# A change to a kernel

A Trainium2 kernel in Tile for eight cores. Each change is traced through the code before it is run; then its result is given, and at the end why.

## The inputs

From the reference program:

~~~python
kernel_name = 'mk_decoder_postln_d1_seqx_r4_445c36'
~~~

The reference program's inputs, by name, type and shape, before any split over the cores:

~~~text
x: bfloat16 [4, 512, 512]
ctx_1024: bfloat16 [4, 512, 256]
L0_attn_log_decay: bfloat16 [16]
L0_attn_Wq: bfloat16 [512, 512]
L0_attn_Wk: bfloat16 [512, 512]
L0_attn_Wv: bfloat16 [512, 512]
L0_attn_Wo: bfloat16 [512, 512]
L0_attn_Wg1: bfloat16 [512, 32]
L0_attn_Wg2: bfloat16 [32, 512]
L0_attn_norm_w: bfloat16 [512]
L0_xattn_Wq: bfloat16 [128, 256]
L0_xattn_bq: bfloat16 [128]
L0_xattn_Wk: bfloat16 [128, 256]
L0_xattn_bk: bfloat16 [128]
L0_ffn_gate_w: bfloat16 [512, 1536]
L0_ffn_up_w: bfloat16 [512, 1536]
L0_ffn_down_w: bfloat16 [1536, 512]
L0_ffn_gate_scale: bfloat16 [1536]
L0_ffn_up_scale: bfloat16 [1536]
L0_ffn_down_scale: bfloat16 [512]
~~~

## The kernel

This version passes the check below.

~~~python
import numpy as np
from concourse import bass, mybir
BF = mybir.dt.bfloat16
F32 = mybir.dt.float32
I16 = mybir.dt.int16
ACT = mybir.ActivationFunctionType
ALU = mybir.AluOpType
AX = mybir.AxisListType
ET = mybir.EngineType
GROUPS = [list(range(8))]
EPS = 1e-5
def input_shard_spec():
    b = ("core_a", "core_b")
    return {
        "x": (b, "hbm", None),
        "ctx_1024": (b, None, None),
        "L0_ffn_gate_w": (b, "hbm"),
        "L0_ffn_up_w": (b, "hbm"),
        "L0_ffn_down_w": (b, "hbm"),
        "L0_ffn_down_scale": ("hbm",),
        "L0_ffn_gate_scale": ("hbm",),
        "L0_ffn_up_scale": (b,),
    }
def _constants():
    p = np.arange(128)
    hm = ((p[:, None] // 32) == np.arange(4)[None, :]).astype(np.float32)
    c = np.zeros((128, 168), np.float32)
    c[:, 0:4] = hm / 128.0
    c[:, 32:36] = hm
    c[:, 37] = 1.0
    c[:, 40:168] = 0.5 * ((p[:, None] % 32) == (p[None, :] // 32))
    return c
def kernel(tc, ins, outs):
    nc = tc.nc
    out = outs[0]
    import ml_dtypes
    cb_np = _constants()
    cb_dram = nc.inline_tensor(cb_np.astype(ml_dtypes.bfloat16), name="consts_bf")
    with tc.sbuf_pool(name="sb", bufs=1) as sb, tc.sbuf_pool(name="wk", bufs=3) as wk, tc.psum_pool(
        name="ps", bufs=7
    ) as psp, tc.psum_pool(name="pw", bufs=1) as pwp:
        W1 = [sb.tile([128, 8, 768], BF, name=f"W1{i}") for i in range(2)]
        W2 = sb.tile([128, 8, 768], BF, name="W2")
        rS = sb.tile([128, 8, 128], BF, name="rS")
        every = [sb.tile([128, 8, 256], BF, name=f"every{j}") for j in range(4)]
        with tc.collective(
            replica_groups=GROUPS, shared_outs=[rS[:], W1[0][:], W1[1][:], W2[:], *[e[:] for e in every]], sems=8
        ) as cc, tc.manual_schedule(engines={ET.PE, ET.Activation, ET.DVE, ET.Pool}):
            _body(tc, ins, out, sb, wk, psp, pwp, cc, W1, W2, rS, every, cb_dram)
def _body(tc, ins, out, sb, wk, psp, pwp, cc, W1, W2, rS, every, cb_dram):
    nc = tc.nc
    sp, act, pool, dve, pe = nc.sync, nc.scalar, nc.gpsimd, nc.vector, nc.tensor
    def ps(shape, dt=F32):
        return psp.tile(shape, dt, tag="ps", name="ps")
    def bcast(dst, src, k):
        inc = cc.remote_dma_broadcast_einops(dst[:], src, remote_sem=cc.sems[k], repeat="R p f -> S p R f")
        cc.wait_inc(cc.sems[k], inc, acquire=[dst[:]])
    def t_(shape, name, dt=BF):
        return sb.tile(shape, dt, name=name)
    ctx = t_([128, 4, 256], "ctx")
    xwq = t_([128, 256], "xwq")
    xwk = t_([128, 256], "xwk")
    bq = t_([128, 1], "bq")
    bk = t_([128, 1], "bk")
    cb = t_([128, 168], "cb")
    xa = t_([128, 2, 512], "xa")
    wq = t_([128, 4, 512], "wq")
    wkk = t_([128, 4, 512], "wkk")
    wv = t_([128, 4, 512], "wv")
    wo = t_([128, 4, 512], "wo")
    wg1 = t_([128, 4, 32], "wg1")
    wg2 = t_([32, 512], "wg2")
    nw = t_([128, 128], "nw")
    ldb = t_([128, 16], "ldb")
    fw1 = t_([128, 1536], "fw1")
    fw2 = t_([128, 3, 256], "fw2")
    us = t_([128, 3], "us")
    us32 = t_([128, 3], "us32", F32)
    gs = t_([128, 768], "gs")
    qg = t_([128, 768], "qg")
    fs2 = t_([128, 256], "fs2")
    def kt(w):
        return w[:, :].rearrange("(k p) e -> p k e", p=128)
    ld = ins["L0_attn_log_decay"]
    sp.dma_start(out=xa[:], in_=ins["x"][0].rearrange("(t p) d -> p t d", p=128))
    act.dma_start(out=ldb[:], in_=ld[None, :].broadcast_to([128, 16]))
    act.preload_act_table_set("natural_log_exp_and_others")
    sp.dma_start(out=wkk[:, 0:2, :], in_=kt(ins["L0_attn_Wk"])[:, 0:2, :])
    sp.dma_start(out=wkk[:, 2:4, :], in_=kt(ins["L0_attn_Wk"])[:, 2:4, :])
    sp.dma_start(out=cb[:], in_=cb_dram[:, :])
    sp.dma_start(out=wg1[:], in_=kt(ins["L0_attn_Wg1"]))
    sp.dma_start(out=wv[:], in_=kt(ins["L0_attn_Wv"]))
    sp.dma_start(out=wg2[:], in_=ins["L0_attn_Wg2"][:, :])
    sp.dma_start(out=wq[:], in_=kt(ins["L0_attn_Wq"]))
    sp.dma_start(out=ctx[:], in_=ins["ctx_1024"][0].rearrange("(t p) c -> p t c", p=128))
    sp.dma_start(out=xwq[:], in_=ins["L0_xattn_Wq"][:, :])
    sp.dma_start(out=xwk[:], in_=ins["L0_xattn_Wk"][:, :])
    sp.dma_start(out=bq[:], in_=ins["L0_xattn_bq"][:].unsqueeze(1))
    sp.dma_start(out=bk[:], in_=ins["L0_xattn_bk"][:].unsqueeze(1))
    sp.dma_start(out=fw1[:, 0:768], in_=ins["L0_ffn_gate_w"][:, :])
    sp.dma_start(out=gs[:], in_=ins["L0_ffn_gate_scale"][None, :].broadcast_to([128, 768]))
    sp.dma_start(out=fw1[:, 768:1536], in_=ins["L0_ffn_up_w"][:, :])
    sp.dma_start(
        out=nw[:], in_=ins["L0_attn_norm_w"][:].rearrange("(e c) -> e c", e=4).unsqueeze(1).broadcast_to([4, 32, 128])
    )
    sp.dma_start(out=wo[:], in_=kt(ins["L0_attn_Wo"]))
    sp.dma_start(out=fw2[:], in_=ins["L0_ffn_down_w"][:, :].rearrange("(t p) o -> p t o", p=128))
    sp.dma_start(out=us[:], in_=ins["L0_ffn_up_scale"][:].rearrange("(t p) -> p t", p=128))
    sp.dma_start(out=fs2[:], in_=ins["L0_ffn_down_scale"][None, :].broadcast_to([128, 256]))
    ident = t_([128, 128], "ident")
    hmask = cb[:, 32:36]
    wu = t_([128, 512], "wu")
    epsc = t_([128, 1], "epsc", F32)
    ones = t_([128, 1], "ones")
    mhalf = t_([128, 1], "mhalf", F32)
    dve.memset(wu[:], 0.0)
    dve.memset(epsc[:], EPS)
    dve.memset(ones[:], 1.0)
    dve.memset(mhalf[:], -0.5)
    pw = pwp.tile([128, 512], F32, name="pw")
    for _ in range(5):
        pe.matmul(pw[:], lhsT=wu[:, 0:128], rhs=wu[:], start=True, stop=True)
    def warm(n):
        for _ in range(n):
            pe.matmul(pw[:], lhsT=wu[:, 0:128], rhs=wu[:], start=True, stop=True)
    diff = t_([128, 128], "diff", F32)
    kidx = t_([128, 1], "kidx", F32)
    qidx = t_([128, 128], "qidx", F32)
    pool.iota(diff[:], [[1, 128]], base=0, channel_multiplier=-1, allow_small_or_imprecise_dtypes=True)
    dve.tensor_scalar(ident[:], diff[:], 0.0, None, ALU.is_equal)
    dve.tensor_scalar(diff[:], diff[:], 0.0, None, ALU.max)
    pool.iota(kidx[:], [[0, 1]], base=127, channel_multiplier=-1, allow_small_or_imprecise_dtypes=True)
    pool.iota(qidx[:], [[1, 128]], base=1, channel_multiplier=0, allow_small_or_imprecise_dtypes=True)
    dmat = t_([128, 4, 4, 128], "dmat")
    prod = t_([128, 4, 4, 128], "prod", F32)
    ldb32 = t_([128, 16], "ldb32", F32)
    lm = t_([128, 4, 4], "lm", F32)
    ldp32 = t_([128, 4], "ldp32", F32)
    kd = t_([128, 16], "kd", F32)
    cdec = t_([128, 4], "cdec", F32)
    qdec = t_([128, 4, 128], "qdec")
    qprod = t_([128, 4, 128], "qprod", F32)
    def ld_lane():
        dve.tensor_tensor(
            lm[:], ldb32[:].rearrange("p (e h) -> p e h", h=4), hmask.unsqueeze(1).broadcast_to([128, 4, 4]), ALU.mult
        )
        dve.tensor_reduce(ldp32[:], lm[:], AX.X, ALU.add)
    def q_prod(eng):
        eng.tensor_tensor(
            qprod[:], qidx[:].unsqueeze(1).broadcast_to([128, 4, 128]),
            ldp32[:].unsqueeze(2).broadcast_to([128, 4, 128]), ALU.mult,
        )
    ldh = ldb32[:].rearrange("p (e h) -> p h e", h=4)
    def decay_prod(i, eng):
        eng.tensor_tensor(
            prod[:, i, :, :], diff[:].unsqueeze(1).broadcast_to([128, 4, 128]),
            ldh[:, i, :].unsqueeze(2).broadcast_to([128, 4, 128]), ALU.mult,
        )
    def decay_exp(i):
        act.activation(dmat[:, i, :, :], prod[:, i, :, :], ACT.Exp)
    def decay_mask(i):
        pool.affine_select(
            dmat[:, i, :, :], dmat[:, i, :, :], pattern=[[0, 4], [1, 128]], compare_op=ALU.is_ge, fill=0.0, base=0,
            channel_multiplier=-1,
        )
    xT = t_([128, 4, 256], "xT")
    ktok = t_([128, 2, 512], "ktok")
    v = t_([128, 2, 512], "v")
    kd_t = t_([128, 2, 512], "kd_t")
    kT = t_([128, 4, 256], "kT")
    qT = t_([128, 4, 256], "qT")
    def transpose4(src):
        p1 = ps([128, 4, 128], BF)
        for k in range(4):
            pe.transpose(p1[:, k, :], src(k), ident[:])
        return p1
    def evac(eng, dst, src):
        if eng is act:
            act.activation(dst, src, ACT.Copy)
        else:
            dve.tensor_copy(dst, src)
    def square(eng, dst, src):
        if eng is act:
            act.activation(dst, src, ACT.Square)
        else:
            eng.tensor_tensor(dst, src, src, ALU.mult)
    P = {}
    def scores4(j):
        scores(j)
    def x_tr(t):
        P["x", t] = transpose4(lambda k: xa[:, t, k * 128 : (k + 1) * 128])
    def x_ev(t, eng):
        evac(eng, xT[:, :, t * 128 : (t + 1) * 128], P["x", t][:])
    def k_tr(t):
        P["kt", t] = transpose4(lambda k: ktok[:, t, k * 128 : (k + 1) * 128])
    def kt_ev(t, eng):
        evac(eng, kT[:, :, t * 128 : (t + 1) * 128], P["kt", t][:])
    def v_proj(t):
        p1 = P["v", t] = ps([128, 512])
        for k in range(4):
            pe.matmul(p1[:], lhsT=xT[:, k, t * 128 : (t + 1) * 128], rhs=wv[:, k, :], start=k == 0, stop=k == 3)
    def v_silu(t):
        act.activation(v[:, t, :], P["v", t][:], ACT.Silu)
    def k_proj(k2):
        if k2 == 0:
            for t in range(2):
                P["k", t] = ps([128, 512])
        for t in range(2):
            for k in (2 * k2, 2 * k2 + 1):
                pe.matmul(
                    P["k", t][:], lhsT=xT[:, k, t * 128 : (t + 1) * 128], rhs=wkk[:, k, :], start=k == 0, stop=k == 3
                )
    def k_silu(t):
        act.activation(ktok[:, t, :], P["k", t][:], ACT.Silu)
    def k_decay(t, eng):
        eng.tensor_tensor(
            kd_t[:, t, :].rearrange("p (h d) -> p h d", h=16),
            ktok[:, t, :].rearrange("p (h d) -> p h d", h=16),
            kd[:].unsqueeze(2).broadcast_to([128, 16, 32]),
            ALU.mult,
        )
    s0c = t_([128, 4, 32], "s0c", F32)
    snd32 = t_([128, 4, 32], "snd32", F32)
    snd = t_([128, 4, 32], "snd")
    def state():
        pS = P["S"] = ps([128, 2, 4, 32])
        for t in range(2):
            for et in range(4):
                for hh in range(4):
                    e = slice((et * 4 + hh) * 32, (et * 4 + hh) * 32 + 32)
                    pe.matmul(
                        pS[32 * hh : 32 * hh + 32, t, et, :], lhsT=kd_t[:, t, e], rhs=v[:, t, e], start=True, stop=True
                    )
    def s_mix():
        pS = P["S"]
        dve.tensor_tensor(snd32[:], pS[:, 0, :, :], cdec[:].unsqueeze(2).broadcast_to([128, 4, 32]), ALU.mult)
        dve.tensor_tensor(snd[:], snd32[:], pS[:, 1, :, :], ALU.add)
    def s_send():
        bcast(rS, snd[:].rearrange("p e d -> p (e d)"), 0)
    def s_own():
        act.activation(s0c[:], P["S"][:, 0, :, :], ACT.Copy)
    def q_proj(j):
        p1 = P["q", j] = ps([128, 4, 128])
        for et in range(4):
            for k in range(4):
                pe.matmul(
                    p1[:, et, :], lhsT=wq[:, k, et * 128 : (et + 1) * 128], rhs=xT[:, k, j * 128 : (j + 1) * 128],
                    start=k == 0, stop=k == 3,
                )
    def q_silu(j):
        act.activation(qT[:, :, j * 128 : (j + 1) * 128], P["q", j][:], ACT.Silu)
    qd = t_([128, 4, 2, 128], "qd")
    def q_decay(j, eng):
        eng.tensor_tensor(qd[:, :, j, :], qT[:, :, j * 128 : (j + 1) * 128], qdec[:], ALU.mult)
    sc = [t_([128, 4, 4, 128], f"sc{j}") for j in range(2)]
    pb = {}
    def scores(j, hhs=range(4)):
        cs = slice(j * 128, (j + 1) * 128)
        for hh in hhs:
            pb[j, hh] = ps([128, 4, 128])
        for et in range(4):
            for hh in hhs:
                r = slice(32 * hh, 32 * hh + 32)
                pe.matmul(pb[j, hh][:, et, :], lhsT=kT[r, et, cs], rhs=qT[r, et, cs], start=True, stop=True)
    raws = {}
    def decay_raw(j, hh):
        raws[j, hh] = wk.tile([128, 4, 128], BF, name="raw", bufs=4)
        act.activation(raws[j, hh][:], pb[j, hh][:], ACT.Copy)
    def decay_pool(j, hh):
        pool.tensor_tensor(sc[j][:, hh, :, :], raws[j, hh][:], dmat[:, hh, :, :], ALU.mult)
    def decayed(j, hh):
        dve.tensor_tensor(sc[j][:, hh, :, :], pb[j, hh][:], dmat[:, hh, :, :], ALU.mult)
    qw1 = t_([128, 1536], "qw1")
    qw2 = t_([128, 768], "qw2")
    qw2s = t_([128, 3, 256], "qw2s")
    def quant_step(dst, src):
        b = wk.tile([128, 768], BF, name="qb", bufs=3)
        dve.tensor_scalar(b[:].bitcast(I16), src.bitcast(I16), 0x7F80, 0x0040, ALU.bitwise_and, ALU.bitwise_or)
        dve.tensor_scalar(b[:], b[:], 1.5 * 2.0**-6, 16.0, ALU.max, ALU.mult)
        g = wk.tile([128, 768], BF, name="qg", bufs=3)
        return b, g
    qup = {}
    f2 = fw2[:].rearrange("p t o -> p (t o)")
    wsrc = [fw1[:, 0:768], fw1[:, 768:1536], f2]
    wdst = [qw1[:, 0:768], qw1[:, 768:1536], qw2[:]]
    def quant_a(i):
        qup[i] = quant_step(None, wsrc[i])
    def quant_b(i, eng):
        b, g = qup[i]
        eng.tensor_tensor(g[:], wsrc[i], b[:], ALU.add)
    def quant_c(i, eng):
        b, g = qup[i]
        eng.tensor_tensor(wdst[i], g[:], b[:], ALU.subtract)
    def quant_d():
        dve.tensor_copy(us32[:], us[:])
        for t in range(3):
            dve.scalar_tensor_tensor(
                qw2s[:, t, :], qw2[:, t * 256 : (t + 1) * 256], us32[:, t : t + 1], fs2[:], ALU.mult, ALU.mult
            )
    def quant_g(eng):
        eng.tensor_tensor(qg[:], qw1[:, 0:768], gs[:], ALU.mult)
    def w_send(i):
        bcast((W1[0], W1[1], W2)[i], (qg[:], wdst[1], qw2s[:].rearrange("p t o -> p (t o)"))[i], 1 + i)
    ctxT = t_([128, 2, 512], "ctxT")
    xwT = t_([128, 4, 128], "xwT")
    bq32 = t_([128, 2], "bq32", F32)
    qk = [t_([128, 512], f"xqk{i}") for i in range(2)]
    att = t_([128, 4, 512], "att")
    asum = t_([128, 4], "asum", F32)
    amax = t_([128, 4], "amax", F32)
    arec = t_([128, 4], "arec", F32)
    attT = t_([128, 4, 512], "attT")
    def ctx_tr(c2):
        P["c", c2] = transpose4(lambda t: ctx[:, t, c2 * 128 : (c2 + 1) * 128])
    def ctx_ev(c2, eng):
        evac(eng, ctxT[:, c2, :], P["c", c2][:].rearrange("p a b -> p (a b)"))
    def xw_tr():
        P["xw"] = transpose4(lambda j: (xwq, xwk)[j // 2][:, (j % 2) * 128 : (j % 2) * 128 + 128])
    def xw_ev(eng):
        evac(eng, xwT[:], P["xw"][:])
    def xqk(i):
        p1 = P["xqk", i] = ps([128, 512])
        for c2 in range(2):
            pe.matmul(p1[:], lhsT=xwT[:, i * 2 + c2, :], rhs=ctxT[:, c2, :], start=c2 == 0, stop=c2 == 1)
    def xqk_ev(i, eng):
        if eng is act:
            act.activation(qk[i][:], P["xqk", i][:], ACT.Identity, bias=bq32[:, i : i + 1])
        else:
            dve.tensor_scalar(qk[i][:], P["xqk", i][:], bq32[:, i : i + 1], None, ALU.add)
    def energy(t):
        p1 = ps([128, 512])
        pe.matmul(p1[:], lhsT=qk[0][:, t * 128 : (t + 1) * 128], rhs=qk[1][:], start=True, stop=True)
        pe_[t] = p1
    def energy_max(t):
        dve.tensor_reduce(amax[:, t : t + 1], pe_[t][:], AX.X, ALU.max, negate=True)
    pe_ = {}
    def energy_exp(t):
        act.activation(att[:, t, :], pe_[t][:], ACT.Exp, bias=amax[:, t : t + 1], accum_out=asum[:, t : t + 1])
    dg = t_([128, 4, 128], "dg")
    def att_norm(t):
        dve.reciprocal(arec[:, t : t + 1], asum[:, t : t + 1])
        dve.tensor_scalar(dg[:, t, :], ident[:], arec[:, t : t + 1], None, ALU.mult)
    def att_tr(t):
        if t == 0:
            for n in range(4):
                pa[n] = ps([128, 4, 128])
        for n in range(4):
            pe.matmul(
                pa[n][:, t, :], lhsT=att[:, t, n * 128 : (n + 1) * 128], rhs=dg[:, t, :], start=True, stop=t != n
            )
            if t == n:
                pe.matmul(pa[n][:, t, :], lhsT=ident[:], rhs=ident[:], start=False, stop=True)
    pa = {}
    def att_ev(n, eng):
        evac(eng, attT[:, n, :], pa[n][:].rearrange("p a b -> p (a b)"))
    g1 = t_([32, 256], "g1")
    gt = t_([128, 4, 256], "gt")
    def gate1(j):
        p1 = P["g1", j] = ps([128, 512])
        for k in range(4):
            pe.matmul(
                p1[0:32, 0:128], lhsT=wg1[:, k, :], rhs=xT[:, k, j * 128 : (j + 1) * 128], start=k == 0, stop=k == 3
            )
    def g1_ev(j, eng):
        evac(eng, g1[:, j * 128 : (j + 1) * 128], P["g1", j][0:32, 0:128])
    def gate2(j):
        p1 = P["g2", j] = ps([128, 4, 128])
        for et in range(4):
            pe.matmul(
                p1[:, et, :], lhsT=wg2[:, et * 128 : (et + 1) * 128], rhs=g1[:, j * 128 : (j + 1) * 128], start=True,
                stop=True,
            )
    def g_tanh(j):
        act.activation(gt[:, :, j * 128 : (j + 1) * 128], P["g2", j][:], ACT.Tanh, scale=0.5)
    pv = nc.gpsimd.partition_id()
    rv = rS[:, bass.ds((pv // 2) * 2, 1), :].rearrange("p o (t e) -> p (o t) e", t=4)
    fl = cb[:, bass.ds(36 + pv % 2, 1)]
    flag = t_([128, 1], "flag")
    Sc = [t_([128, 4, 32], f"Sc{j}") for j in range(2)]
    s1a = t_([128, 4, 32], "s1a", F32)
    def state_flags():
        pool.tensor_copy(flag[:], fl)
    def state0():
        pool.tensor_tensor(Sc[0][:], rv, flag[:].unsqueeze(1).broadcast_to([128, 4, 32]), ALU.mult)
    def state1():
        pool.tensor_tensor(s1a[:], Sc[0][:], cdec[:].unsqueeze(2).broadcast_to([128, 4, 32]), ALU.mult)
        pool.tensor_tensor(Sc[1][:], s1a[:], s0c[:], ALU.add)
    def flags():
        dve.tensor_copy(bq32[:, 0:1], bq[:])
        dve.tensor_copy(bq32[:, 1:2], bk[:])
    exn = t_([128, 128], "exn")
    exw = t_([128, 4, 128], "exw")
    def ex_scale(eng):
        eng.tensor_tensor(exn[:], nw[:], cb[:, 40:168], ALU.mult)
        eng.tensor_tensor(
            exw[:], exn[:].unsqueeze(1).broadcast_to([128, 4, 128]), hmask.unsqueeze(2).broadcast_to([128, 4, 128]),
            ALU.mult,
        )
    onT = t_([128, 4, 256], "onT")
    uT = t_([128, 4, 256], "uT")
    x2T = t_([128, 4, 256], "x2T")
    po, pm, og, osq, rst = {}, {}, {}, {}, {}
    def intra(j):
        po[j] = ps([128, 4, 128])
        for et in range(4):
            for hh in range(4):
                h = et * 4 + hh
                pe.matmul(
                    po[j][32 * hh : 32 * hh + 32, et, :], lhsT=v[:, j, h * 32 : h * 32 + 32], rhs=sc[j][:, hh, et, :],
                    start=et == 0, stop=False, skip_group_check=True,
                )
    def inter(j):
        for et in range(4):
            for hh in range(4):
                r = slice(32 * hh, 32 * hh + 32)
                pe.matmul(
                    po[j][r, et, :], lhsT=Sc[j][r, et, :], rhs=qd[r, et, j, :], start=False, stop=True,
                    skip_group_check=True,
                )
    def gated(j):
        cs = slice(j * 128, (j + 1) * 128)
        og[j] = wk.tile([128, 4, 128], BF, name="og")
        dve.scalar_tensor_tensor(og[j][:], gt[:, :, cs], 1.0, po[j][:], ALU.add, ALU.mult)
    def o_sq(j, eng):
        osq[j] = wk.tile([128, 4, 128], BF, name="osq")
        square(eng, osq[j][:], og[j][:])
    def rms(j):
        pm[j] = ps([128, 512])
        for et in range(4):
            r = slice(32 * et, 32 * et + 32)
            pe.matmul(pm[j][r, 0:128], lhsT=cb[:, 0:32], rhs=osq[j][:, et, :], start=True, stop=True)
    def rms_act(j):
        lnv = wk.tile([128, 128], F32, name="lnv")
        act.activation(lnv[:], pm[j][:, 0:128], ACT.Ln, bias=epsc[:])
        rst[j] = wk.tile([128, 128], BF, name="rst")
        act.activation(rst[j][:], lnv[:], ACT.Exp, scale=-0.5)
    def onorm(j):
        pr = ps([128, 4, 128])
        for et in range(4):
            pe.matmul(pr[:, et, :], lhsT=exw[:, et, :], rhs=rst[j][:], start=True, stop=True)
        prs[j] = pr
    prs = {}
    def onorm_ev(j):
        cs = slice(j * 128, (j + 1) * 128)
        dve.tensor_tensor(onT[:, :, cs], og[j][:], prs[j][:], ALU.mult)
    u2 = {}
    pus = {}
    def oproj_x(j):
        cs = slice(j * 128, (j + 1) * 128)
        pus[j] = ps([128, 4, 128])
        for dt in range(4):
            pe.matmul(
                pus[j][:, dt, :], lhsT=ident[:], rhs=xT[:, dt, cs], start=dt == 0, stop=False, skip_group_check=True
            )
    def oproj(j):
        cs = slice(j * 128, (j + 1) * 128)
        for dt in range(4):
            for et in range(4):
                pe.matmul(
                    pus[j][:, dt, :], lhsT=wo[:, et, dt * 128 : (dt + 1) * 128], rhs=onT[:, et, cs],
                    start=False, stop=et == 3, skip_group_check=True,
                )
    def u_ev(j):
        cs = slice(j * 128, (j + 1) * 128)
        act.activation(uT[:, :, cs], pus[j][:], ACT.Copy)
    def u_sq(j, eng):
        cs = slice(j * 128, (j + 1) * 128)
        u2[j] = wk.tile([128, 4, 128], BF, name="u2")
        square(eng, u2[j][:], uT[:, :, cs])
    st, mv, ve, rs, nm = {}, {}, {}, {}, {}
    def ln_stat(key, i, pz):
        if i == 0:
            st[key] = wk.tile([128, 2, 6], F32, name="st")
        dve.bn_stats(st[key][:, i, :], pz[i][:, 0:256])
    def ln_var(key, j):
        mv[key] = wk.tile([128, 2], F32, name="mv")
        dve.bn_aggr(mv[key][:], st[key][:])
        ve[key] = wk.tile([128, 1], F32, name="ve")
        o, var = ve[key][:], mv[key][:, 1:2]
        if key[0] == "z":
            dve.scalar_tensor_tensor(o, vus[j][:], EPS / 512, var, ALU.mult, ALU.add)
        else:
            dve.tensor_scalar(o, var, EPS, None, ALU.add)
    def ln_rs(key, on_act):
        rs[key] = wk.tile([128, 1], F32, name="rs")
        if on_act:
            ln = wk.tile([128, 1], F32, name="ln")
            act.activation(ln[:], ve[key][:], ACT.Ln)
            act.activation(rs[key][:], ln[:], ACT.Exp, scale=-0.5)
        else:
            pool.tensor_tensor(rs[key][:], ve[key][:], mhalf[:], ALU.pow)
    def ln_nm(key):
        nm[key] = wk.tile([128, 1], F32, name="nm")
        dve.scalar_tensor_tensor(nm[key][:], mv[key][:, 0:1], -1.0, rs[key][:], ALU.mult, ALU.mult)
    def ln_ap(key, i, pz, dst, eng):
        if eng is act:
            act.activation(dst[i][:], pz[i][:, 0:256], ACT.Identity, bias=nm[key][:], scale=rs[key][:])
        else:
            dve.tensor_scalar(dst[i][:], pz[i][:, 0:256], mv[key][:, 0:1], rs[key][:], ALU.subtract, ALU.mult)
    x2 = {}
    pst, pz = {}, {}
    def zstat(j):
        cs = slice(j * 128, (j + 1) * 128)
        pst[j] = ps([128, 2])
        for n in range(4):
            pe.matmul(pst[j][:, 0:1], lhsT=uT[:, n, cs], rhs=ones[:], start=n == 0, stop=n == 3)
        for n in range(4):
            pe.matmul(pst[j][:, 1:2], lhsT=u2[j][:, n, :], rhs=ones[:], start=n == 0, stop=n == 3)
    def zmix(j, i):
        cs = slice(j * 128, (j + 1) * 128)
        if i == 0:
            pz[j] = []
        pz[j].append(ps([128, 512]))
        for n in range(4):
            pe.matmul(
                pz[j][i][:, 0:256], lhsT=uT[:, n, cs], rhs=attT[:, n, 256 * i : 256 * i + 256], start=n == 0, stop=n == 3
            )
    vus = {}
    def zvar(j):
        s1, s2 = pst[j][:, 0:1], pst[j][:, 1:2]
        m2 = wk.tile([128, 1], F32, name="m2")
        dve.tensor_scalar(m2[:], s1, s1, -1.0 / 512, ALU.mult, ALU.mult)
        vu = wk.tile([128, 1], F32, name="vu")
        dve.scalar_tensor_tensor(vu[:], s2, 512 * EPS, m2[:], ALU.add, ALU.add)
        vus[j] = vu
    def x2_ap(j, i, eng):
        if i == 0:
            x2[j] = [wk.tile([128, 256], BF, name=f"x2{h}") for h in range(2)]
        ln_ap(("z", j), i, pz[j], x2[j], eng)
    def x2_tr(j):
        P["x2", j] = transpose4(lambda k: x2[j][k // 2][:, (k % 2) * 128 : (k % 2) * 128 + 128])
    def x2_ev(j, eng):
        evac(eng, x2T[:, :, j * 128 : (j + 1) * 128], P["x2", j][:])
    ov = out[:, :, :].rearrange("b (h c p) d -> c p (b h) d", h=2, c=2)
    fT = [t_([128, 12, 128], f"fT{j}") for j in range(2)]
    pgu = {}
    def ffn_mm(j, grp, which):
        cs = slice(j * 128, (j + 1) * 128)
        p1 = ps([128, 4, 128])
        for i4 in range(4):
            it = grp * 4 + i4
            off = (it % 6) * 128
            for k in range(4):
                pe.matmul(
                    p1[:, i4, :], lhsT=W1[which][:, 2 * k + it // 6, off : off + 128], rhs=x2T[:, k, cs],
                    start=k == 0, stop=k == 3,
                )
        pgu[j, grp, which] = p1
    sgs = {}
    def ffn_sg(j, grp):
        sgs[j, grp] = wk.tile([128, 4, 128], BF, name="sg")
        act.activation(sgs[j, grp][:], pgu[j, grp, 0][:], ACT.Silu)
    def ffn_f(j, grp):
        dve.tensor_tensor(fT[j][:, grp * 4 : grp * 4 + 4, :], pgu[j, grp, 1][:], sgs[j, grp][:], ALU.mult)
    py = {0: [], 1: []}
    def ffn_down(j, i, part):
        cs = slice(j * 128, (j + 1) * 128)
        if part == 0:
            py[j].append(ps([128, 512]))
            for k in range(2):
                pe.matmul(
                    py[j][i][:, k * 128 : (k + 1) * 128], lhsT=x2T[:, 2 * i + k, cs], rhs=ident[:], start=k == 0,
                    stop=False, skip_group_check=True,
                )
        for it in (range(8), range(8, 12))[part]:
            a, t = it // 3, it % 3
            pe.matmul(
                py[j][i][:, 0:256], lhsT=fT[j][:, it, :], rhs=W2[:, 2 * a + i, t * 256 : (t + 1) * 256],
                start=False, stop=it == 11, skip_group_check=True,
            )
    yt = {}
    def y_ap(j, i, eng):
        if i == 0:
            yt[j] = [wk.tile([128, 256], BF, name=f"y{h}") for h in range(2)]
        ln_ap(("y", j), i, py[j], yt[j], eng)
    def y_send(j, i):
        bcast(every[2 * j + i], yt[j][i][:], 4 + 2 * j + i)
        sp.dma_start(out=ov[j][:, :, 256 * i : 256 * i + 256], in_=every[2 * j + i][:])
    x_tr(0)
    dve.tensor_copy(ldb32[:], ldb[:])
    act.activation(kd[:], ldb[:], ACT.Exp, scale=kidx[:])
    decay_prod(1, dve)
    decay_prod(3, pool)
    x_tr(1)
    x_ev(0, act)
    decay_prod(0, dve)
    decay_exp(1)
    decay_prod(2, pool)
    x_ev(1, dve)
    decay_exp(3)
    ld_lane()
    warm(1)
    k_proj(0)
    decay_exp(0)
    q_prod(dve)
    decay_mask(3)
    decay_exp(2)
    decay_mask(1)
    k_proj(1)
    act.activation(cdec[:], ldp32[:], ACT.Exp, scale=128.0)
    act.activation(qdec[:], qprod[:], ACT.Exp)
    decay_mask(2)
    v_proj(1)
    act.preload_act_table_set("silu_and_others")
    state_flags()
    decay_mask(0)
    gate1(1)
    v_proj(0)
    g1_ev(1, dve)
    k_silu(1)
    k_silu(0)
    gate2(1)
    k_decay(1, pool)
    v_silu(0)
    ctx_tr(0)
    k_decay(0, dve)
    xw_tr()
    v_silu(1)
    k_tr(0)
    xw_ev(dve)
    ctx_ev(0, act)
    state()
    kt_ev(0, dve)
    g_tanh(1)
    gate1(0)
    s_mix()
    q_proj(0)
    g1_ev(0, act)
    s_own()
    flags()
    quant_a(1)
    s_send()
    gate2(0)
    q_silu(0)
    ex_scale(dve)
    k_tr(1)
    ctx_tr(1)
    g_tanh(0)
    q_decay(0, pool)
    scores4(0)
    kt_ev(1, dve)
    ctx_ev(1, act)
    q_proj(1)
    decayed(0, 3)
    decay_raw(0, 2)
    state0()
    decayed(0, 1)
    xqk(1)
    decay_pool(0, 2)
    q_silu(1)
    decayed(0, 0)
    xqk(0)
    xqk_ev(1, act)
    quant_a(0)
    scores4(1)
    state1()
    xqk_ev(0, act)
    intra(0)
    decayed(1, 2)
    inter(0)
    decay_raw(1, 0)
    quant_b(0, pool)
    energy(1)
    gated(0)
    energy(0)
    act.preload_act_table_set("natural_log_exp_and_others")
    energy(3)
    energy_max(1)
    energy_max(0)
    decay_pool(1, 0)
    decay_raw(1, 1)
    o_sq(0, dve)
    energy_exp(0)
    warm(3)
    energy(2)
    energy_max(3)
    rms(0)
    decay_pool(1, 1)
    rms_act(0)
    energy_max(2)
    energy_exp(3)
    att_norm(0)
    q_decay(1, pool)
    decayed(1, 3)
    energy_exp(2)
    att_norm(3)
    warm(4)
    intra(1)
    energy_exp(1)
    quant_c(0, pool)
    att_norm(2)
    inter(1)
    onorm(0)
    gated(1)
    att_tr(0)
    att_tr(2)
    att_norm(1)
    att_tr(3)
    o_sq(1, act)
    onorm_ev(0)
    quant_g(pool)
    att_tr(1)
    rms(1)
    oproj_x(0)
    att_ev(1, act)
    att_ev(2, dve)
    oproj(0)
    rms_act(1)
    att_ev(3, dve)
    w_send(0)
    att_ev(0, dve)
    onorm(1)
    u_ev(0)
    onorm_ev(1)
    oproj_x(1)
    u_sq(0, act)
    zmix(0, 0)
    quant_b(1, dve)
    zstat(0)
    ln_stat(("z", 0), 0, pz[0])
    zmix(0, 1)
    quant_c(1, pool)
    zvar(0)
    oproj(1)
    ln_stat(("z", 0), 1, pz[0])
    ln_var(("z", 0), 0)
    quant_a(2)
    ln_rs(("z", 0), False)
    u_ev(1)
    w_send(1)
    act.preload_act_table_set("silu_and_others")
    quant_b(2, pool)
    ln_nm(("z", 0))
    warm(1)
    zmix(1, 0)
    x2_ap(0, 0, dve)
    x2_ap(0, 1, dve)
    zmix(1, 1)
    ln_stat(("z", 1), 0, pz[1])
    x2_tr(0)
    u_sq(1, dve)
    x2_ev(0, act)
    ln_stat(("z", 1), 1, pz[1])
    zstat(1)
    quant_c(2, dve)
    ffn_mm(0, 0, 0)
    zvar(1)
    ln_var(("z", 1), 1)
    quant_d()
    ffn_mm(0, 1, 0)
    ln_rs(("z", 1), False)
    ffn_sg(0, 0)
    ln_nm(("z", 1))
    ffn_mm(0, 2, 0)
    x2_ap(1, 0, dve)
    w_send(2)
    ffn_sg(0, 1)
    x2_ap(1, 1, dve)
    x2_tr(1)
    ffn_sg(0, 2)
    ffn_mm(0, 0, 1)
    x2_ev(1, act)
    ffn_mm(1, 1, 0)
    ffn_f(0, 0)
    ffn_mm(0, 1, 1)
    ffn_sg(1, 1)
    ffn_mm(1, 1, 1)
    ffn_f(0, 1)
    ffn_mm(0, 2, 1)
    ffn_f(1, 1)
    ffn_down(0, 0, 0)
    ffn_f(0, 2)
    ffn_down(0, 0, 1)
    ffn_down(0, 1, 0)
    ln_stat(("y", 0), 0, py[0])
    ffn_down(0, 1, 1)
    ffn_mm(1, 0, 1)
    ln_stat(("y", 0), 1, py[0])
    ln_var(("y", 0), 0)
    ffn_mm(1, 0, 0)
    ln_rs(("y", 0), False)
    ln_nm(("y", 0))
    y_ap(0, 0, dve)
    ffn_mm(1, 2, 0)
    y_ap(0, 1, act)
    ffn_sg(1, 0)
    y_send(0, 0)
    y_send(0, 1)
    ffn_mm(1, 2, 1)
    ffn_f(1, 0)
    ffn_sg(1, 2)
    act.preload_act_table_set("natural_log_exp_and_others")
    ffn_down(1, 0, 0)
    ffn_f(1, 2)
    ffn_down(1, 0, 1)
    ffn_down(1, 1, 0)
    ln_stat(("y", 1), 0, py[1])
    ffn_down(1, 1, 1)
    ln_stat(("y", 1), 1, py[1])
    ln_var(("y", 1), 1)
    ln_rs(("y", 1), True)
    ln_nm(("y", 1))
    y_ap(1, 0, dve)
    y_ap(1, 1, act)
    y_send(1, 0)
    y_send(1, 1)
~~~

## The check

Each version is built for the chip and then run in the instruction-level simulator with its race detector on. The run must end, and the outputs must be finite and agree with the reference within bounds. A version can fail by a data race, a semaphore race, a deadlock, NaN or inf, wrong values, a read of memory that it has not written, or a refusal by the build. The simulator fills memory that was never written with NaN and refuses most reads of bytes that still belong to an earlier tile. Tile gives a tile its slot at its first write; tiles of one tag take their slots in the order in which the code first writes them, while other ready work may be reordered; a deadlock over slots is found when the kernel is built.

## Change 1, to the kernel above

~~~diff
--- before.py
+++ after.py
@@ -1,5 +1,6 @@
 import numpy as np
 from concourse import bass, mybir
+from concourse.libnrt import CoreAddress, get_dma_mask_from_physical, logical_to_physical_core_id
 BF = mybir.dt.bfloat16
 F32 = mybir.dt.float32
 I16 = mybir.dt.int16
@@ -576,6 +577,29 @@
     def y_send(j, i):
         bcast(every[2 * j + i], yt[j][i][:], 4 + 2 * j + i)
         sp.dma_start(out=ov[j][:, :, 256 * i : 256 * i + 256], in_=every[2 * j + i][:])
+    def y_send_last():
+        def to_rank0(arm):
+            first = arm.logical - arm.logical % 8
+            phys = logical_to_physical_core_id(first, arm.node_id_4)
+            return CoreAddress.from_physical(phys), phys
+        for arm in tc.SwitchCoreId([ET.Pool], n=512):
+            rank = arm.logical % 8
+            to, phys = to_rank0(arm)
+            mask = get_dma_mask_from_physical(int(arm) % 128, phys)
+            for i in range(2):
+                cc.remote_dma(
+                    every[2 + i][:, rank, :], yt[1][i][:], remote_sem=cc.sems[6 + i], pid=to.pnc, routing_id=to.rid,
+                    dma_engine_mask=mask,
+                )
+            if rank == 0:
+                n_inc = 0
+                for r in range(8):
+                    src = logical_to_physical_core_id(arm.logical + r, arm.node_id_4)
+                    n_inc += bin(get_dma_mask_from_physical(src, phys)).count("1")
+                for i in range(2):
+                    cc.wait_inc(cc.sems[6 + i], n_inc, acquire=[every[2 + i][:]])
+        for i in range(2):
+            sp.dma_start(out=ov[1][:, :, 256 * i : 256 * i + 256], in_=every[2 + i][:])
     x_tr(0)
     dve.tensor_copy(ldb32[:], ldb[:])
     act.activation(kd[:], ldb[:], ACT.Exp, scale=kidx[:])
@@ -802,5 +826,4 @@
     ln_nm(("y", 1))
     y_ap(1, 0, dve)
     y_ap(1, 1, act)
-    y_send(1, 0)
-    y_send(1, 1)
+    y_send_last()
~~~

### Trace

1. Hunks in order.
 - The import adds `CoreAddress`, `get_dma_mask_from_physical` and `logical_to_physical_core_id`. It touches no buffer.
 - The second hunk defines `y_send_last()`. It touches `every[2]`, `every[3]`, `yt[1][0]`, `yt[1][1]`, `cc.sems[6]`, `cc.sems[7]` and `ov[1]`. It has a 512-way switch on Pool and two DMAs on SP.
 - The third hunk replaces `y_send(1, 0)` and `y_send(1, 1)` with one call. Two broadcasts, their two waits on every core and their two output DMAs go away.

2. What did the removed calls give each core? `y_send(1, i)` ran `bcast(every[2 + i], yt[1][i][:], 6 + i)`. In it, `cc.remote_dma_broadcast_einops(dst[:], src, ..., repeat="R p f -> S p R f")` sent each source R's [128, 256] tile to every destination S at `[:, R, :]`. Then `cc.wait_inc(cc.sems[k], inc, acquire=[dst[:]])` ran on every core. So all eight cores held a full [128, 8, 256] tile before SP stored it. That arrival and that wait both have to be replaced.

3. Indices of the new sends, run by hand.
 - Logical core 0: `rank` = 0 and `first` = 0. It sends `yt[1][0]` to `every[2][:, 0, :]` on core 0, then `yt[1][1]` to `every[3][:, 0, :]`.
 - Logical core 3: `rank` = 3 and `first` = 0. It sends to slice 3 of `every[2]` and `every[3]` on core 0.
 - Logical core 7: `rank` = 7 and `first` = 0. It sends to slice 7 on core 0.
 - Each source is [128, 256] BF16 and each destination slice is [128, 256] BF16.
 The eight slices are disjoint and together cover 8 × 256 columns. There is no overlap between senders at core 0.

4. Is the source complete when it is sent? `y_ap(1, 0, dve)` writes `yt[1][0]` and `y_ap(1, 1, act)` writes `yt[1][1]`, both ahead of the call. The tiles are the same objects that the old broadcast named, so Tile sees a read after a write. Names match: `yt[j]` is made at `i == 0` under key 1, and `yt[1][i]` is read. This closes on the `y_ap` lines.

5. Can rank 0's wait be met too early, or never? Take `cc.sems[6]`. Each sender uses `dma_engine_mask=get_dma_mask_from_physical(int(arm) % 128, phys)`. The receiver adds, for r = 0 to 7, the bit count of `get_dma_mask_from_physical(src, phys)`, with `src` the physical id of logical core r.
 - If every mask had m bits, the total would be 8m, reached only when all eight senders have finished.
 - The self-send at r = 0 is counted, and core 0 does send to itself.
 - Sems 6 and 7 are separate for i = 0 and i = 1, and the earlier calls use 0 to 5: `bcast(rS, ..., 0)`, `1 + i` for the weights, and 4 and 5 for `y_send(0, ...)`.
 The Trainium skill's DMA page says that a DMA's semaphore counts its participating engines and that only the full count means all data landed. A sum over every sender's engines is the full count, so no partial set meets it. Whether a remote send posts one increment per mask bit is decided inside `cc.remote_dma`, which is not printed. The sender's `int(arm) % 128` and the receiver's mapping from logical to physical agree if `int(arm)` is the physical id; that definition is not printed either.

6. Does the switch hang on some arm? On ranks 1 to 7 the arm has two sends and no wait. On rank 0 it has two sends and then two waits, so its own sends precede the waits. No rank waits on rank 0 inside this function, and no cycle shows. All eight cores reach the call with the same earlier work.

7. Operand legality: the switch is on Pool, and the sends read SBUF tiles and write SBUF tiles. No PSUM operand appears. SP stores SBUF to DRAM as before. `every[2]` and `every[3]` are in `shared_outs`, so they are permitted remote targets. No new tile is allocated. Whether the builder accepts a wait in some arms only cannot be read from these lines.

8. Now the two final DMAs: `sp.dma_start(out=ov[1][:, :, 256 * i : 256 * i + 256], in_=every[2 + i][:])`. They stand after the `for arm` loop, at the function's own indentation, so every core runs them. Who writes `every[2]` on core 3 before that read?
 - The sends name core 0 alone: `first = arm.logical - arm.logical % 8` gives 0 for logical cores 0 to 7, and `pid=to.pnc` carries that core.
 - `y_send(0, 0)` and `y_send(0, 1)` write `every[0]` and `every[1]` only, since 2·0 + i is 0 or 1.
 - No memset or other instruction names `every[2]` or `every[3]`.
 - `if rank == 0:` keeps cores 1 to 7 from any wait, but a wait would not help, as nothing is sent to them.
 So on cores 1 to 7 all 8 × 256 columns of both tiles are unwritten at the read.

9. Could those bytes have a finite value from elsewhere? `every[j]` comes from pool `sb` with `bufs=1` and a name of its own, so it does not rotate through another tile's slot. The simulator fills unwritten memory with NaN. The SP DMA is a plain copy, so NaN goes into `ov[1]` on cores 1 to 7. With i = 0 and 1 this covers all columns of the c = 1 half of the rows.

10. Does the check look at those cores? In the passing code every core assembled and stored the complete output. No printed line limits the comparison to rank 0, and the check says that the outputs must be finite. A harness that takes only core 0's output would not see the NaN there, and that selection is not printed. Even so, the read of unwritten tiles occurs on seven cores.

11. On core 0 itself, is SP's read ordered after arrival? `cc.wait_inc(..., acquire=[every[2 + i][:]])` sits in the switch, and the SP DMA reads the same tile later in the program. The language treats a conditional block as one discrete unit with tracked accesses, so core 0's part closes there.

12. Weighing: core 0's path looks consistent in slices, semaphores and order. Cores 1 to 7 certainly store tiles that nobody wrote, on every schedule. The fill makes that NaN in the output, which is the first expected symptom; being named as an unwritten read is the near alternative. The remaining doubt is a check that looks at rank 0 only, then a builder refusal of the switch. The forecast is NaN in the outputs of ranks other than 0.

Verdict before the run: it produces NaN or inf (chance of passing: 27 in 100).

### Result

The version read memory that it had not written, or went out of bounds.

~~~text
concourse.bass_interp.WorkerFailure: Worker process crashed during simulation: 2 (exit code 1), 3 (exit code 1), 5 (exit code 1)
Worker 2 raised RuntimeError: Attempt to read data for sbuf tensor every2_112 (id: 12) accessed memory that's uninitialized
(The other workers' errors are in this exception's `raised`, and on stderr.)
~~~

## Trying a fix

Step 8 found it. Worker 2 read its own `every2_112`, the tile `every[2]`, at the `sp.dma_start` below the loop; workers 3 and 5 also crashed. The store must run only where slices arrive, so it belongs in rank 0's arm, on Pool, the switch's one engine.

~~~diff
--- before.py
+++ after.py
@@ -599,6 +599,5 @@
                 for i in range(2):
                     cc.wait_inc(cc.sems[6 + i], n_inc, acquire=[every[2 + i][:]])
-        for i in range(2):
-            sp.dma_start(out=ov[1][:, :, 256 * i : 256 * i + 256], in_=every[2 + i][:])
+                    pool.dma_start(out=ov[1][:, :, 256 * i : 256 * i + 256], in_=every[2 + i][:])
     x_tr(0)
     dve.tensor_copy(ldb32[:], ldb[:])
~~~

Only rank 0 now reads `every[2]` and `every[3]`, each after the count announced just before in the same arm, so no unwritten tile is read. The main risk is that ranks 1 to 7 leave `ov[1]` unwritten, which fails if the check compares their outputs. A wrong `n_inc` on core 0 could also have been hidden by the first crash. A pass looks more likely than not, because the change aims at rank 0 alone. Chance of passing: 70 in 100.

The patched version passed the check.

The run confirms that rank 0's counts and store hold, and that the check accepts ranks 1 to 7 leaving `ov[1]` unwritten; the patched version was not run on a chip. It is a cure: the unwritten read is gone, and no order is added beyond the announced counts. Against the passing kernel it gives up the complete output on those ranks, which change 1 had already lost, and the stores' place on SP's queue.

## Why change 1 failed

A dependent after the join waits for the largest count announced in any arm, the other arms being padded to it. So ranks 1 to 7 do not hang at the store: it goes on to bytes that no send delivered. A count orders a read but writes nothing.

In the passing kernel the broadcast filled all slices on all cores before the same store.

On a chip those ranks would store leftover SBUF bytes into `out`. Whether anyone uses their `out` is not printed, and it was not run.

The trace in hindsight. The cause was right but the predicted symptom was not: step 8 decided it.

False: step 9, "NaN goes into `ov[1]`", and step 12, "NaN in the output, which is the first expected symptom": the read itself is refused.
Step 8, "keeps cores 1 to 7 from any wait": their later read waits for the padded largest count.
Step 6, "then two waits": `cc.wait_inc` executes nothing here; it only declares. Step 2, "ran on every core", has the same fault; its conclusion stands, as SP's store reads the acquired tile and so waits for the count.
Step 11 rests on the "discrete unit"; the order comes from the declared count on `acquire`.

Step 5 left the increments per mask bit open; the patched version keeps that arithmetic and passes, so the simulator accepts it. Step 7's doubt about a wait in some arms is settled by the build. Step 10's doubt: the patched version stores that half on rank 0 alone and passes, so the check does not need it from the other ranks.

To carry over. When an all-core broadcast is replaced by sends to one rank, check every later read of the destination on the other ranks: a join that pads their count lets the read go on, but writes no bytes.
